# A change to a kernel

A Trainium2 kernel in raw Bass. Each change is traced through the code before it is run; then its result is given, and at the end why.

## The kernel

This version passes the check below. Parts that the changes do not touch are left out, as marked.

~~~python
from contextlib import ExitStack
import concourse.bass as bass
from concourse import mybir
ALU = mybir.AluOpType
ACT = mybir.ActivationFunctionType
AX = mybir.AxisListType
ET = mybir.EngineType
F16 = mybir.dt.float16
F32 = mybir.dt.float32
I32 = mybir.dt.int32
ABSMAX = bass.bass_isa.ReduceOp.absmax
ds = bass.ds
P = 128
# ... lines 14 to 16 left out
MASKED = -3.0e38
def ceil_div(a, b):
    return -(-a // b)
class Stage:
# ... lines 21 to 27 stand in the diff
        self.hidden_lo = [sem(f"{name}_hidden_lo_{c}") for c in range(chunks)]
        self.down = sem(f"{name}_down")
        self.taken = sem(f"{name}_taken")
def lora_moe_kernel(nc, x, cond, w_base, b_base, lora_a, lora_b, skill_gate, skill_up, skill_down,
                    shared_gate, shared_up, shared_down, out):
    B, S, C = x.shape
    E, R, _ = lora_a.shape
    F = shared_gate.shape[1]
# ... lines 36 to 38 left out
    TILE = 512
    TB = TILE // S
    NT = B * S // TILE
    SUB = TILE // P
    QB = P // S
    CHUNKS = F // P
    XRING = 4
    FIRST = 5
    LATER = NT - FIRST
    GROUP = 12
    GW = GROUP * S
    GQ = GW // P
    BLOCKS = (2 * B + E * (GROUP - 1)) // GROUP
    SLOTS = BLOCKS * GROUP
# ... lines 53 to 59 stand in the diff
            return ctx.enter_context(nc.sbuf_tensor(name, shape, dt))
        def psum(name, shape):
            return ctx.enter_context(nc.psum_tensor(name, shape, F32))
        def sem(name):
            return ctx.enter_context(nc.semaphore(name))
        expert_out = nc.dram_tensor("expert_out", [SLOTS, S, C], F32, kind="Internal").ap()
        ps_gate = psum("ps_gate", [P, 2, TILE])
        ps_up = psum("ps_up", [P, 2, TILE])
        ps_down = psum("ps_down", [P, 2, TILE])
        ps_misc = psum("ps_misc", [P, 2, TILE])
        ps_xt, ps_lora, ps_x1 = ps_gate, ps_up, ps_down
        ident = sb("ident", [P, P], F32)
# ... lines 72 to 80 left out
        quarter = sb("quarter", [P, QB], F32)
        block_slot = sb("block_slot", [1, BLOCKS, E - 1], F32)
# ... lines 83 to 87 left out
        ring = sb("ring", [P, XRING, SUB, C], F32)
        pair = sb("pair", [P, 2, TILE], F32)
        x1t = sb("x1t", [P, B * S], F32)
        x1s = sb("x1s", [P, B, 2, S], F16)
        w32 = sb("w32", [P, 3, E + 1, F], F32)
        w16 = sb("w16", [P, 3, (E + 1) * WSTRIDE], F16)
        base = sb("base", [P, FIRST, TILE], F32)
# ... lines 95 to 97 left out
        tmp_c = sb("tmp_c", [P, 16], F32)
# ... lines 99 to 102 left out
        ends = sb("ends", [P, E], F32)
# ... lines 104 to 109 left out
        dst_i = sb("dst_i", [1, SLOTS], I32)
        src_i = sb("src_i", [1, SLOTS], I32)
        exp_f = sb("exp_f", [1, BLOCKS], F32)
        exp_i = sb("exp_i", [1, BLOCKS], I32)
        slot_w = sb("slot_w", [P, BLOCKS * GQ], F32)
        peak = sb("peak", [P, 2, 4], F32)
        peak_all = sb("peak_all", [P, 2, 4], F32)
# ... lines 117 to 119 left out
        scale = sb("scale", [P, 2, 4], F32)
# ... lines 121 to 123 left out
        y_scale = sb("y_scale", [P, 2], F32)
        y_unit = sb("y_unit", [P, 2], F32)
        act_g = sb("act_g", [P, 2, TILE], F32)
        hid = sb("hid", [P, 2, TILE], F32)
        hid_hi = sb("hid_hi", [P, 2, CHUNKS, TILE], F16)
        hid_lo = sb("hid_lo", [P, 2, CHUNKS, TILE], F16)
        gathered = sb("gathered", [P, 2, GROUP, 2, S], F16)
# ... lines 131 to 136 stand in the diff
        x1_unit = pair
        slot_id = act_g[:, 0, 0:SLOTS]
        land_id = act_g[0:1, 1, 0:SLOTS]
        spare = ring[:].rearrange("p t q c -> p (t q c)")
        row_z, row_a, row_c = (spare[0:1, i * SLOTS:(i + 1) * SLOTS] for i in range(3))
        w_slot = spare[:, 3 * SLOTS:4 * SLOTS]
        cmp_b = spare[0:1, 4 * SLOTS:4 * SLOTS + BLOCKS * (E - 1)].rearrange(
# ... lines 144 to 147 left out
        gate_in, up_in, down_in = sem("gate_in"), sem("up_in"), sem("down_in")
# ... lines 149 to 155 left out
        maps_ready, rows_ps, rows_out, routed = (
            sem("maps_ready"), sem("rows_ps"), sem("rows_out"), sem("routed"))
        xt_ps, xt_out, lora_ps, lora_mixed, x1_ps, x1_out = (
            sem("xt_ps"), sem("xt_out"), sem("lora_ps"), sem("lora_mixed"), sem("x1_ps"),
            sem("x1_out"))
        peaks_a, peaks_b, peaks_all_a, peaks_all_b, scale_a, scale_b = (
            sem("peaks_a"), sem("peaks_b"), sem("peaks_all_a"), sem("peaks_all_b"),
            sem("scale_a"), sem("scale_b"))
        down_squares = sem("down_squares")
        x1_hi, x1_lo = sem("x1_hi"), sem("x1_lo")
# ... lines 166 to 173 stand in the diff
        x_dram = x.rearrange("b s c -> (b s) c").rearrange("(t q p) c -> t p q c", q=SUB, p=P)
        out_dram = out.rearrange("b s c -> (b s) c").rearrange("(t q p) c -> t p q c", q=SUB, p=P)
        rows_dram = expert_out[0:2 * B].rearrange("r s c -> (r s) c").rearrange(
            "(t q p) c -> t p q c", q=SUB, p=P)
        def values(engine, ap, least, most):
            _, v = nc.values_load_multi_w_load_instructions(
# ... lines 180 to 192 stand in the diff
        @block.sync
        def _(sp):
            sp.dma_start(cond_sb[:], cond).then_inc(cond_in, 16)
            sp.dma_start(wb_sb, w_base).then_inc(small_in, 16)
            sp.dma_start(la_sb, lora_a.rearrange("e r c -> (e r) c")).then_inc(small_in, 16)
            sp.dma_start(lb_sb.rearrange("o (e r) -> o e r", e=E), lora_b.rearrange("e o r -> o e r")).then_inc(small_in, 16)
            sp.dma_start(bias[:], b_base.rearrange("(o u) -> o u", u=1)).then_inc(small_in, 16)
            for r in range(XRING):
                sp.dma_start(ring[:, r], x_dram[r]).then_inc(x_in[r], 16)
            with sp.Fori(XRING, NT - XRING + 1, XRING) as t:
                for r in range(XRING):
                    sp.wait_ge(xt_ps, t - XRING + r + 1)
# ... lines 205 to 243 stand in the diff
            pe.wait_ge(consts, 1)
            pe.wait_ge(small_in, 64)
            pe.wait_ge(cond_in, 16)
            pe.transpose(ps_misc[:, 0, 0:P], wb_sb, ident[:])
            pe.transpose(ps_misc[:, 0, P:2 * P], la_sb, ident[:])
            pe.transpose(ps_misc[:, 0, 2 * P:3 * P], lb_sb, ident[:])
            pe.transpose(ps_misc[0:E, 0, 3 * P:4 * P], cond_sb[:], ident[:]).then_inc(small_tr, 1)
# ... lines 251 to 293 left out
            pe.matmul(ps_misc[0:1, 0, 0:SLOTS], b128_h[:], second_h[:], start=False, stop=True)
            pe.matmul(ps_misc[0:1, 1, 0:SLOTS], ones_h[:], below_h[:, 0], start=True, stop=True)
            pe.wait_ge(x1_out, NT)
            pe.matmul(ps_down[:, 1, 0:SLOTS], w_col[:, 0], slot1, start=True, stop=False)
# ... lines 298 to 339 stand in the diff
                return w16[:, kind, a:a + P]
# ... lines 341 to 386 stand in the diff
            def expert_block(k, j):
                par = (stage_b.parity + j) % 2
                first = isinstance(k, int) and k == 0
                if first:
                    now = values(ET.PE, exp_i[0:1, 0:1], 0, (E - 1) * WSTRIDE)[0]
# ... lines 392 to 421 stand in the diff
            act.dma_start(w32[:, 1, SHARED], shared_up).then_inc(shared_in, 16)
            act.dma_start(w32[:, 2, SHARED].rearrange("p (c h) -> p c h", c=CHUNKS),
                          shared_down.rearrange("(c p) h -> p c h", p=P)).then_inc(shared_in, 16)
            act.dma_start(w32[:, 2, 0:E].rearrange("p e (c h) -> p (e c) h", c=CHUNKS),
                          skill_down.rearrange("e (c p) h -> p (e c) h", p=P)).then_inc(down_in, 16)
            act.dma_start(w32[:, 0, 0:E], skill_gate.rearrange("e h i -> h e i")).then_inc(gate_in, 16)
            act.dma_start(w32[:, 1, 0:E], skill_up.rearrange("e h i -> h e i")).then_inc(up_in, 16)
# ... lines 429 to 444 left out
            def x_hi(t):
                split_hi(x1s[:, ds(t * TB, TB), 0], x1t[:, ds(t * TILE, TILE)].rearrange(
                    "p (b s) -> p b s", s=S), scale[:, 0, 0:1], x1_hi)
            def w_hi(kind, e, which, done):
                split_hi(w16[:, kind, ds(e * WSTRIDE, F)], w32[:, kind, ds(e, 1)].rearrange(
                    "p u f -> p (u f)"), scale[:, which, kind + 1:kind + 2], done)
            act.wait_ge(scale_a, 1)
            w_hi(0, SHARED, 0, ws_hi)
            x_hi(0)
# ... lines 454 to 460 stand in the diff
                elif not first:
                    act.wait_ge(st.hidden[CHUNKS + c - 2], k)
                elif prev is not None:
                    act.wait_ge(prev.hidden[CHUNKS + c - 2], prev.n)
                nc.scalar.activation(act_g[:, c % 2, 0:width], ps_gate[:, c % 2, 0:width],
                                     ACT.Gelu_apprx_tanh, scale=g_scale[:, which:which + 1]
                                     ).then_inc(st.gelu[c], 1)
            def hidden_hi(st, prev, k, c, par, width):
                act.wait_ge(st.hidden[c], k + 1)
                if c == 0:
                    if not isinstance(k, int) or k >= 2:
                        act.wait_ge(st.down, k - 1)
                    elif k == 0 and prev is not None:
# ... lines 474 to 510 stand in the diff
            chain = [0]
            def link(ins):
                chain[0] += 1
                ins.then_inc(dve_chain, 1)
                dve.wait_ge(dve_chain, chain[0])
# ... lines 516 to 613 left out
            def x_lo(t):
                b = ds(t * TB, TB)
                dve.wait_ge(x1_hi, t + 1)
                lo(x1s[:, b, 1], x1t[:, ds(t * TILE, TILE)].rearrange("p (b s) -> p b s", s=S),
                   scale[:, 0, 0:1], x1s[:, b, 0], x1_lo)
            def w_lo(kind, e, which, done):
                lo(w16[:, kind, ds(e * WSTRIDE + F, F)],
                   w32[:, kind, ds(e, 1)].rearrange("p u f -> p (u f)"),
                   scale[:, which, kind + 1:kind + 2], w16[:, kind, ds(e * WSTRIDE, F)], done)
            dve.wait_ge(ws_hi, 1)
            w_lo(0, SHARED, 0, ws_lo)
            x_lo(0)
            dve.wait_ge(ws_hi, 2)
            w_lo(1, SHARED, 0, ws_lo)
            dve.wait_ge(ws_hi, 3)
# ... lines 629 to 634 stand in the diff
                    dve.wait_ge(st.hidden_lo[c - 2], k + 1)
                elif not first:
                    dve.wait_ge(st.hidden_hi[CHUNKS + c - 2], k)
                    dve.wait_ge(st.hidden_lo[CHUNKS + c - 2], k)
                v.scalar_tensor_tensor(hid[:, c % 2, 0:width], ps_up[:, c % 2, 0:width],
                                       u_scale[:, which:which + 1], act_g[:, c % 2, 0:width],
                                       ALU.mult, ALU.mult).then_inc(st.hidden[c], 1)
            def hidden_lo(st, k, c, par, width):
                dve.wait_ge(st.hidden_hi[c], k + 1)
                v.tensor_tensor(hid_lo[:, par, c, 0:width], hid[:, c % 2, 0:width],
                                hid_hi[:, par, c, 0:width], ALU.subtract
                                ).then_inc(st.hidden_lo[c], 1)
            def stage_start(prev):
# ... lines 648 to 710 stand in the diff
                    ).then_inc(stage_b.taken, 1)
# ... lines 712 to 738 stand in the diff
            chain = [0]
            def link(ins):
                chain[0] += 1
                ins.then_inc(pool_chain, 1)
                pool.wait_ge(pool_chain, chain[0])
# ... lines 744 to 749 left out
            g.affine_select(out=adapter_rows[:], in_=adapter_rows[:], compare_op=ALU.is_ge, fill=0.0,
                            base=R - 1, pattern=[[-1, P]], channel_multiplier=R).then_inc(consts, 1)
# ... lines 752 to 771 left out
            link(g.affine_select(out=quarter[:], in_=quarter[:], compare_op=ALU.is_ge, fill=0.0,
                                 base=S - 1, pattern=[[S, QB]], channel_multiplier=-1))
# ... lines 774 to 777 left out
            link(g.tensor_scalar(below_h[:, 1], slot_id, pos[:, 1:2], None, ALU.is_gt))
            g.tensor_tensor(taken_h[:], slot1, slot2, ALU.add)
            g.tensor_copy(second_h[:], slot2)
            g.tensor_tensor(below_h[:, 0], below_h[:, 0], below_h[:, 1], ALU.add).then_inc(maps_ready, 1)
# ... lines 782 to 833 stand in the diff
        "L1_cond_shared_up", "L1_cond_shared_down"]
_OUT = ((128, 32, 128), "float32")
def kernel(**inputs):
# ... lines 837 to 852 left out
~~~

## The check

Each version is built for the chip and then run in the instruction-level simulator with its race detector on. The run must end, and the outputs must be finite and agree with the reference within bounds. A version can fail by a data race, a semaphore race, a deadlock, NaN or inf, wrong values, a read of memory that it has not written, or a refusal by the build. The simulator fills memory that was never written with NaN and refuses most reads of bytes that still belong to an earlier tile.

## Change 1, to the kernel above

~~~diff
--- before.py
+++ after.py
@@ -21,7 +21,8 @@
     def __init__(self, sem, name, n, chunks, parity):
         self.n, self.parity = n, parity
         self.last_parity = (parity + n - 1) % 2
-        self.gate_up = [sem(f"{name}_gate_up_{c}") for c in range(chunks)]
+        self.gate = [sem(f"{name}_gate_{c}") for c in range(chunks)]
+        self.up = [sem(f"{name}_up_{c}") for c in range(chunks)]
         self.gelu = [sem(f"{name}_gelu_{c}") for c in range(chunks)]
         self.hidden = [sem(f"{name}_hidden_{c}") for c in range(chunks)]
         self.hidden_hi = [sem(f"{name}_hidden_hi_{c}") for c in range(chunks)]
@@ -53,7 +54,10 @@
     FILLS = ceil_div(B, GROUP)
     LAND = 2 * B
     WSTRIDE = 2 * F
+    SP_SLOTS = GROUP - 2
     SHARED = E
+    FINALS = list(range(FIRST, NT)) + list(range(FIRST))
+    STORES = [FIRST] + list(range(FIRST)) + list(range(FIRST + 1, NT))
     assert FIRST % 2 == 1 and LATER % 2 == 1 and NT % XRING == 0 and GW % P == 0
     with ExitStack() as ctx:
         def sb(name, shape, dt):
@@ -131,6 +135,8 @@
         y_sb = sb("y_sb", [P, 2, GQ, C], F32)
         slot1 = hid[:, 0, 0:SLOTS]
         slot2 = hid[:, 1, 0:SLOTS]
+        back = w32[:].rearrange("p a e f -> p (a e f)")[:, 0:NT * 2 * TILE].rearrange(
+            "p (t h n) -> p t h n", h=2, n=TILE)
         x_scaled = y_sb[:].rearrange("p j q c -> p (j q c)")[:, 0:TILE]
         wb_sb, la_sb, lb_sb = (base[:, 2, i * P:i * P + P] for i in range(3))
         xt, mixed = pair, base[:, 0:2]
@@ -166,8 +172,8 @@
         ws_hi, ws_lo, we_hi, we_lo = sem("ws_hi"), sem("ws_lo"), sem("we_hi"), sem("we_lo")
         x1_unit_a, x1_unit_c = sem("x1_unit_a"), sem("x1_unit_c")
         slots_in, scattered = sem("slots_in"), [sem("scattered_0"), sem("scattered_1")]
-        back_in = [sem("back_in_0"), sem("back_in_1")]
-        back_sum, base_sum, stored = sem("back_sum"), sem("base_sum"), sem("stored")
+        back_in = [sem(f"back_in_{t}") for t in range(NT)]
+        back_sum, finished, stored = sem("back_sum"), sem("finished"), sem("stored")
         stage_a = Stage(sem, "first", FIRST, CHUNKS, 0)
         stage_b = Stage(sem, "block", BLOCKS, CHUNKS, (stage_a.last_parity + 1) % 2)
         stage_c = Stage(sem, "later", LATER, CHUNKS, (stage_b.last_parity + 1) % 2)
@@ -180,13 +186,22 @@
                 ap, engines=[engine], min_val=least, max_val=most,
                 skip_runtime_bounds_check_because="the routing gives values in these bounds")
             return v
-        def steps(e, n, step):
-            step(0, 0)
-            with e.Fori(1, n - 1 if n % 2 else n - 2, 2) as k:
-                step(k, 1)
-                step(k + 1, 0)
-            if n % 2 == 0:
-                step(n - 1, 1)
+        def steps(e, n, step, peel=2):
+            for k in range(peel):
+                step(k, k % 2)
+            turns = (n - peel) // 2
+            with e.Fori(peel, peel + 2 * turns - 1, 2) as k:
+                step(k, 0)
+                step(k + 1, 1)
+            if n % 2:
+                step(n - 1, 0)
+        def scatter(e, engine, k, j, first, count):
+            rows = values(engine, dst_i[0:1, ds(k * GROUP + first, count)], 0, SLOTS - 1)
+            e.wait_ge(stage_b.taken, k + 1)
+            for i in range(count):
+                q, part = divmod(first + i, QB)
+                e.dma_start(expert_out[ds(rows[i], 1)].rearrange("u s c -> (u s) c"),
+                            y_sb[S * part:S * part + S, j, q]).then_inc(scattered[j], 16)
         def share(n, i, of):
             return range(n * i // of, n * (i + 1) // of)
         block = ctx.enter_context(nc.Block())
@@ -205,39 +220,18 @@
                     sp.dma_start(ring[:, r], x_dram[ds(t + r, 1)].rearrange("u p q c -> p (u q) c")
                                  ).then_inc(x_in[r], 16)
             sp.wait_ge(routed, 1)
-            def scatter(k, j):
-                for a in range(0, GROUP, QB):
-                    rows = values(ET.SP, dst_i[0:1, ds(k * GROUP + a, QB)], 0, SLOTS - 1)
-                    if a == 0:
-                        sp.wait_ge(stage_b.taken, k + 1)
-                    for i in range(QB):
-                        sp.dma_start(
-                            expert_out[ds(rows[i], 1)].rearrange("u s c -> (u s) c"),
-                            y_sb[S * i:S * i + S, j, a // QB]).then_inc(scattered[j], 16)
-            steps(sp, BLOCKS, scatter)
+            steps(sp, BLOCKS, lambda k, j: scatter(sp, ET.SP, k, j, 0, SP_SLOTS))
             for j in range(2):
                 sp.wait_ge(scattered[j], 16 * BLOCKS // 2 * GROUP)
-            def fetch(t, j):
-                if 2 <= t < FIRST + 2:
-                    sp.wait_ge(base_sum, t - 1)
-                elif t >= 2:
-                    sp.wait_ge(stored, 16 * (t - 1))
+            for t in FINALS:
                 for h in range(2):
-                    sp.dma_start(ring[:, 2 * j + h],
-                                 rows_dram[h * NT + t]
-                                 ).then_inc(back_in[j], 16)
-            fetch(0, 0)
-            fetch(1, 1)
-            for t in range(NT):
-                if t < FIRST:
-                    sp.wait_ge(base_sum, t + 1)
-                    sp.dma_start(out_dram[t], base[:, t].rearrange("p (q c) -> p q c", q=SUB)
-                                 ).then_inc(stored, 16)
-                else:
-                    sp.wait_ge(stage_c.taken, t - FIRST + 1)
-                    sp.dma_start(out_dram[t], ring[:, 2 * (t % 2)]).then_inc(stored, 16)
-                if t + 2 < NT:
-                    fetch(t + 2, t % 2)
+                    sp.dma_start(back[:, t, h].rearrange("p (q c) -> p q c", q=SUB),
+                                 rows_dram[h * NT + t]).then_inc(back_in[t], 16)
+            for n, t in enumerate(STORES):
+                sp.wait_ge(finished, n + 1)
+                done = base[:, t] if t < FIRST else back[:, t, 0]
+                sp.dma_start(out_dram[t], done.rearrange("p (q c) -> p q c", q=SUB)
+                             ).then_inc(stored, 16)
             sp.wait_ge(stored, 16 * NT)
         @block.tensor
         def _(pe):
@@ -298,42 +292,38 @@
             pe.matmul(ps_down[:, 1, 0:SLOTS], w_col[:, 1], slot2, start=False, stop=True
                       ).then_inc(rows_ps, 1)
             def gate_up(st, prev, k, c, weights, moving):
-                first = isinstance(k, int) and k == 0
-                if c >= 2:
-                    pe.wait_ge(st.hidden[c - 2], k + 1)
-                elif not first:
-                    pe.wait_ge(st.hidden[CHUNKS + c - 2], k)
-                elif prev is not None:
-                    pe.wait_ge(prev.hidden[CHUNKS + c - 2], prev.n)
                 x_hi, x_lo, width = moving
-                for kind, bank in ((0, ps_gate), (1, ps_up)):
+                for kind, bank, reads, last, done in (
+                        (0, ps_gate, st.gelu, prev and prev.gelu, st.gate),
+                        (1, ps_up, st.hidden, prev and prev.hidden, st.up)):
+                    if c >= 2:
+                        pe.wait_ge(reads[c - 2], k + 1)
+                    elif not isinstance(k, int) or k > 0:
+                        pe.wait_ge(reads[CHUNKS + c - 2], k)
+                    elif prev is not None:
+                        pe.wait_ge(last[CHUNKS + c - 2], prev.n)
                     w_hi, w_lo = weights(kind, c * P), weights(kind, F + c * P)
                     o = bank[:, c % 2, 0:width]
                     pe.matmul(o, w_hi, x_hi, start=True, stop=False)
                     pe.matmul(o, w_hi, x_lo, start=False, stop=False)
-                    mm = pe.matmul(o, w_lo, x_hi, start=False, stop=True)
-                mm.then_inc(st.gate_up[c], 1)
-            def down(st, k, par, subs, weights, with_x1, last_sub):
-                if 0 in subs:
-                    for c in range(CHUNKS):
-                        pe.wait_ge(st.hidden_hi[c], k + 1)
-                        pe.wait_ge(st.hidden_lo[c], k + 1)
-                    if with_x1 is not None:
-                        pe.wait_ge(with_x1, k + 1)
-                for q in subs:
+                    pe.matmul(o, w_lo, x_hi, start=False, stop=True).then_inc(done[c], 1)
+            def down(st, k, par, c, weights, subs):
+                pe.wait_ge(st.hidden_hi[c], k + 1)
+                pe.wait_ge(st.hidden_lo[c], k + 1)
+                w_hi = weights(2, c * P)
+                for q in range(subs):
                     o = ps_down[:, par, q * P:q * P + P]
-                    for c in range(CHUNKS):
-                        h_hi = hid_hi[:, par, c, q * P:q * P + P]
-                        h_lo = hid_lo[:, par, c, q * P:q * P + P]
-                        w_hi, w_lo = weights(2, c * P), weights(2, F + c * P)
-                        pe.matmul(o, h_hi, w_hi, start=(c == 0), stop=False)
-                        pe.matmul(o, h_hi, w_lo, start=False, stop=False)
-                        mm = pe.matmul(o, h_lo, w_hi, start=False,
-                                       stop=(c == CHUNKS - 1 and with_x1 is None))
-                    if with_x1 is not None:
-                        mm = pe.matmul(o, x1_unit[:, par, q * P:q * P + P], ident[:],
-                                       start=False, stop=True)
-                if last_sub in subs:
+                    pe.matmul(o, hid_hi[:, par, c, q * P:q * P + P], w_hi,
+                              start=(c == 0 and q == 0), stop=False, skip_group_check=True)
+                    pe.matmul(o, hid_lo[:, par, c, q * P:q * P + P], w_hi,
+                              start=False, stop=False, skip_group_check=True)
+                w_lo = weights(2, F + c * P)
+                last = c == CHUNKS - 1
+                for q in range(subs):
+                    mm = pe.matmul(ps_down[:, par, q * P:q * P + P],
+                                   hid_hi[:, par, c, q * P:q * P + P], w_lo, start=False,
+                                   stop=last and st is stage_b, skip_group_check=True)
+                if last and st is stage_b:
                     mm.then_inc(st.down, 1)
             def shared_weights(kind, at):
                 a = SHARED * WSTRIDE + at
@@ -341,46 +331,31 @@
             def expert_weights(offset):
                 return lambda kind, at: w16[:, kind, at:][:, ds(offset, P)]
             def tile_moving(t):
-                xs = x1s[:, ds(t * TB, TB)]
+                xs = x1s[:, t * TB:t * TB + TB]
                 return xs[:, :, 0], xs[:, :, 1], TILE
             def block_moving(par):
                 return gathered[:, par, :, 0], gathered[:, par, :, 1], GW
-            def shared_down(st, k, par, subs, with_x1):
-                down(st, k, par, subs, shared_weights, with_x1, SUB - 1)
-            def block_down(k, par, subs, offset):
-                st = stage_b
-                weights = expert_weights(offset)
-                for c in range(CHUNKS):
-                    pe.wait_ge(st.hidden_hi[c], k + 1)
-                    pe.wait_ge(st.hidden_lo[c], k + 1)
-                    w_hi = weights(2, c * P)
-                    for q in subs:
-                        o = ps_down[:, par, q * P:q * P + P]
-                        pe.matmul(o, hid_hi[:, par, c, q * P:q * P + P], w_hi,
-                                  start=(c == 0 and q == 0), stop=False, skip_group_check=True)
-                        pe.matmul(o, hid_lo[:, par, c, q * P:q * P + P], w_hi,
-                                  start=False, stop=False, skip_group_check=True)
-                    w_lo = weights(2, F + c * P)
-                    for q in subs:
+            def shared_down(st, k, par, c, x1_ready):
+                down(st, k, par, c, shared_weights, SUB)
+                if c == CHUNKS - 1:
+                    pe.wait_ge(x1_ready, k + 1)
+                    for q in range(SUB):
                         mm = pe.matmul(ps_down[:, par, q * P:q * P + P],
-                                       hid_hi[:, par, c, q * P:q * P + P], w_lo, start=False,
-                                       stop=(c == CHUNKS - 1), skip_group_check=True)
-                mm.then_inc(st.down, 1)
+                                       x1_unit[:, par, q * P:q * P + P], ident[:],
+                                       start=False, stop=True, skip_group_check=True)
+                    mm.then_inc(st.down, 1)
             pe.wait_ge(ws_hi, 3)
             pe.wait_ge(ws_lo, 3)
-            def first_tile(k, j):
-                par = (stage_a.parity + j) % 2
+            for k in range(FIRST):
+                par = (stage_a.parity + k) % 2
                 pe.wait_ge(x1_hi, k + 1)
                 pe.wait_ge(x1_lo, k + 1)
-                m = tile_moving(k)
-                for c in range(CHUNKS):
-                    gate_up(stage_a, None, k, c, shared_weights, m)
-                    if c in (1, 2) and not (isinstance(k, int) and k == 0):
-                        subs = range(SUB // 2) if c == 1 else range(SUB // 2, SUB)
-                        shared_down(stage_a, k - 1, 1 - par, subs, x1_unit_a)
-                if isinstance(k, int):
-                    pe.wait_ge(rows_out, 1)
-            steps(pe, FIRST, first_tile)
+                for c in range(CHUNKS):
+                    gate_up(stage_a, None, k, c, shared_weights, tile_moving(k))
+                    if k == 1 and c == 0:
+                        pe.wait_ge(rows_out, 1)
+                    if k > 0:
+                        shared_down(stage_a, k - 1, 1 - par, c, x1_unit_a)
             pe.wait_ge(we_hi, 3 * E)
             pe.wait_ge(we_lo, 3 * E)
             pe.wait_ge(routed, 1)
@@ -392,30 +367,26 @@
                 else:
                     last, now = values(ET.PE, exp_i[0:1, ds(k - 1, 2)], 0, (E - 1) * WSTRIDE)
                 pe.wait_ge(slots_in, k + 1)
-                m = block_moving(par)
-                for c in range(CHUNKS):
-                    gate_up(stage_b, stage_a, k, c, expert_weights(now), m)
-                    if first and c in (1, 2):
-                        subs = range(SUB // 2) if c == 1 else range(SUB // 2, SUB)
-                        shared_down(stage_a, FIRST - 1, 1 - par, subs, x1_unit_a)
-                    if not first and c == 2:
-                        block_down(k - 1, 1 - par, range(GQ), last)
+                for c in range(CHUNKS):
+                    gate_up(stage_b, stage_a, k, c, expert_weights(now), block_moving(par))
+                    if first:
+                        shared_down(stage_a, FIRST - 1, 1 - par, c, x1_unit_a)
+                    else:
+                        down(stage_b, k - 1, 1 - par, c, expert_weights(last), GQ)
             steps(pe, BLOCKS, expert_block)
-            def later_tile(k, j):
-                par = (stage_c.parity + j) % 2
-                m = tile_moving(k + FIRST)
-                first = isinstance(k, int) and k == 0
-                if first:
-                    last = values(ET.PE, exp_i[0:1, BLOCKS - 1:BLOCKS], 0, (E - 1) * WSTRIDE)[0]
-                for c in range(CHUNKS):
-                    gate_up(stage_c, stage_b, k, c, shared_weights, m)
-                    if first and c == 2:
-                        block_down(BLOCKS - 1, 1 - par, range(GQ), last)
-                    if not first and c in (1, 2):
-                        subs = range(SUB // 2) if c == 1 else range(SUB // 2, SUB)
-                        shared_down(stage_c, k - 1, 1 - par, subs, x1_unit_c)
-            steps(pe, LATER, later_tile)
-            shared_down(stage_c, LATER - 1, stage_c.last_parity, range(SUB), x1_unit_c)
+            last = values(ET.PE, exp_i[0:1, BLOCKS - 1:BLOCKS], 0, (E - 1) * WSTRIDE)[0]
+            for k in range(LATER):
+                par = (stage_c.parity + k) % 2
+                for c in range(CHUNKS):
+                    gate_up(stage_c, stage_b, k, c, shared_weights, tile_moving(k + FIRST))
+                    if k > 0:
+                        shared_down(stage_c, k - 1, 1 - par, c, x1_unit_c)
+                    elif c < 2:
+                        for d in (2 * c, 2 * c + 1):
+                            down(stage_b, BLOCKS - 1, 1 - par, d, expert_weights(last), GQ)
+            pe.wait_ge(finished, 1)
+            for c in range(CHUNKS):
+                shared_down(stage_c, LATER - 1, stage_c.last_parity, c, x1_unit_c)
         @block.scalar
         def _(act):
             act.dma_start(w32[:, 0, SHARED], shared_gate).then_inc(shared_in, 16)
@@ -454,7 +425,7 @@
             w_hi(1, SHARED, 0, ws_hi)
             w_hi(2, SHARED, 0, ws_hi)
             def gelu(st, prev, k, c, width, which):
-                act.wait_ge(st.gate_up[c], k + 1)
+                act.wait_ge(st.gate[c], k + 1)
                 first = isinstance(k, int) and k == 0
                 if c >= 2:
                     act.wait_ge(st.hidden[c - 2], k + 1)
@@ -474,37 +445,49 @@
                         act.wait_ge(prev.down, prev.n - 1)
                 nc.scalar.activation(hid_hi[:, par, c, 0:width], hid[:, c % 2, 0:width], ACT.Copy
                                      ).then_inc(st.hidden_hi[c], 1)
-            def units(st, prev, k, j, width, which):
-                par = (st.parity + j) % 2
-                for c in range(CHUNKS):
-                    gelu(st, prev, k, c, width, which)
+            def x1_in_units(st, k, par, t, done):
+                if k >= 2:
+                    act.wait_ge(st.down, k - 1)
+                nc.scalar.activation(x1_unit[:, par], x1t[:, t * TILE:t * TILE + TILE], ACT.Copy,
+                                     scale=y_unit[:, 0:1]).then_inc(done, 1)
+            UNITS = FIRST * CHUNKS
+            for k in range(FIRST):
+                par = (stage_a.parity + k) % 2
+                for c in range(CHUNKS):
+                    n = k * CHUNKS + c
+                    gelu(stage_a, None, k, c, TILE, 0)
                     if c >= 1:
-                        hidden_hi(st, prev, k, c - 1, par, width)
-                hidden_hi(st, prev, k, CHUNKS - 1, par, width)
-            def x1_in_units(st, prev, k, par, t, done):
-                if not isinstance(k, int) or k >= 2:
-                    act.wait_ge(st.down, k - 1)
-                nc.scalar.activation(x1_unit[:, par], x1t[:, ds(t * TILE, TILE)], ACT.Copy,
-                                     scale=y_unit[:, 0:1]).then_inc(done, 1)
-            def first_tile_start(k, j):
-                units(stage_a, None, k, j, TILE, 0)
-                x1_in_units(stage_a, None, k, (stage_a.parity + j) % 2, k, x1_unit_a)
-            x_hi(1)
-            x_hi(2)
-            for k in range(FIRST):
-                first_tile_start(k, k % 2)
-                x_hi(k + NT - FIRST)
-                if k == 2:
-                    act.wait_ge(scale_b, 1)
-                    act.wait_ge(down_squares, 1)
-                if k >= 2:
-                    for n in share(3 * E, k - 2, FIRST - 2):
-                        w_hi(n % 3, n // 3, 1, we_hi)
-            steps(act, BLOCKS, lambda k, j: units(stage_b, stage_a, k, j, GW, 1))
-            def later_tile(k, j):
-                units(stage_c, stage_b, k, j, TILE, 0)
-                x1_in_units(stage_c, stage_b, k, (stage_c.parity + j) % 2, k + FIRST, x1_unit_c)
-            steps(act, LATER, later_tile)
+                        hidden_hi(stage_a, None, k, c - 1, par, TILE)
+                    if n % 2 == 0 and n // 2 + 1 < NT:
+                        x_hi(n // 2 + 1)
+                    if n == 4:
+                        act.wait_ge(scale_b, 1)
+                        act.wait_ge(down_squares, 1)
+                    if n >= 4:
+                        for i in share(3 * E, n - 4, UNITS - 4):
+                            w_hi(i % 3, i // 3, 1, we_hi)
+                hidden_hi(stage_a, None, k, CHUNKS - 1, par, TILE)
+            def expert_block(k, j):
+                par = (stage_b.parity + j) % 2
+                for c in range(CHUNKS):
+                    gelu(stage_b, stage_a, k, c, GW, 1)
+                    if c >= 1:
+                        hidden_hi(stage_b, stage_a, k, c - 1, par, GW)
+                    if c == 2 and not (isinstance(k, int) and k < 2):
+                        scatter(act, ET.Activation, k - 2, j, SP_SLOTS, GROUP - SP_SLOTS)
+                hidden_hi(stage_b, stage_a, k, CHUNKS - 1, par, GW)
+            steps(act, BLOCKS, expert_block, 4)
+            for k in range(LATER):
+                par = (stage_c.parity + k) % 2
+                x1_in_units(stage_c, k, par, k + FIRST, x1_unit_c)
+                for c in range(CHUNKS):
+                    gelu(stage_c, stage_b, k, c, TILE, 0)
+                    if c >= 1:
+                        hidden_hi(stage_c, stage_b, k, c - 1, par, TILE)
+                    if k == 0 and c in (1, 3):
+                        b = BLOCKS - 2 + c // 2
+                        scatter(act, ET.Activation, b, b % 2, SP_SLOTS, GROUP - SP_SLOTS)
+                hidden_hi(stage_c, stage_b, k, CHUNKS - 1, par, TILE)
         @block.vector
         def _(dve):
             v = nc.vector
@@ -629,6 +612,7 @@
             w_lo(2, SHARED, 0, ws_lo)
             def hidden(st, k, c, width, which):
                 dve.wait_ge(st.gelu[c], k + 1)
+                dve.wait_ge(st.up[c], k + 1)
                 first = isinstance(k, int) and k == 0
                 if c >= 2:
                     dve.wait_ge(st.hidden_hi[c - 2], k + 1)
@@ -648,63 +632,79 @@
                 for c in range(CHUNKS - 2, CHUNKS):
                     dve.wait_ge(prev.hidden_hi[c], prev.n)
                     dve.wait_ge(prev.hidden_lo[c], prev.n)
-            def units(st, k, j, width, which, own_lo, between):
-                par = (st.parity + j) % 2
-                for c in range(CHUNKS):
-                    hidden(st, k, c, width, which)
-                    if c >= 1 and own_lo:
-                        hidden_lo(st, k, c - 1, par, width)
-                    if c == 2 and between is not None:
-                        between()
-                if own_lo:
-                    hidden_lo(st, k, CHUNKS - 1, par, width)
             def take_base(k, par):
                 dve.wait_ge(stage_a.down, k + 1)
                 v.tensor_scalar(base[:, ds(k, 1)].rearrange("p u n -> p (u n)"), ps_down[:, par],
                                 y_scale[:, 0:1], None, ALU.mult).then_inc(stage_a.taken, 1)
-            units(stage_a, 0, 0, TILE, 0, False, lambda: x_lo(1))
-            x_lo(2)
-            dve.wait_ge(down_squares, 1)
-            root = peak[:, 1, 3:4].bitcast(I32)
-            link(v.tensor_scalar(root, tmp_c[:, 15:16].bitcast(I32), 1, None, ALU.arith_shift_right))
-            v.tensor_scalar(root, root, float(127 << 22), None, ALU.add)
-            dve.wait_ge(gate_in, 16)
-            dve.wait_ge(up_in, 16)
-            v.tensor_reduce(peak[:, 1, 2:3], w32[:, 1, 0:E].rearrange("p e f -> p (e f)"), AX.X,
-                            ALU.max, apply_absolute_value=True)
-            v.tensor_reduce(peak[:, 1, 1:2], w32[:, 0, 0:E].rearrange("p e f -> p (e f)"), AX.X,
-                            ALU.max, apply_absolute_value=True)
-            v.tensor_copy(peak[:, 1, 0:1], peak_all[:, 0, 0:1]).then_inc(peaks_b, 1)
-            units(stage_a, 1, 1, TILE, 0, False, lambda: take_base(0, stage_a.parity))
-            dve.wait_ge(maps_ready, 1)
-            dve.wait_ge(rows_out, 1)
-            link(v.tensor_scalar(row_c, row_z, 512.0, None, ALU.add))
-            link(v.scalar_tensor_tensor(row_c, row_z, 0.0, row_c, ALU.is_lt, ALU.mult))
-            link(v.scalar_tensor_tensor(row_a, row_z, 0.0, row_a, ALU.is_ge, ALU.mult))
-            link(v.tensor_tensor(dst_i[:], row_c, row_a, ALU.add))
-            link(v.tensor_scalar(src_i[:], dst_i[:], B - 1, None, ALU.bitwise_and))
-            link(v.tensor_tensor(cmp_b, block_slot[:], ends[0:1, 0:E - 1].rearrange(
-                "p (u e) -> p u e", u=1).broadcast_to([1, BLOCKS, E - 1]), ALU.is_ge))
-            link(v.tensor_reduce(exp_f[:], cmp_b, AX.X, ALU.add))
-            link(v.tensor_scalar(exp_i[:], exp_f[:], float(WSTRIDE), None, ALU.mult))
-            dve.wait_ge(peaks_all_b, 1)
-            scales(1, scale_b)
-            link(v.tensor_tensor(
-                w_slot.rearrange("p (n j) -> p n j", j=QB), w_slot.rearrange("p (n j) -> p n j", j=QB),
-                quarter[:].rearrange("p (u j) -> p u j", u=1).broadcast_to([P, BLOCKS * GQ, QB]),
-                ALU.mult))
-            link(v.tensor_reduce(slot_w[:], w_slot.rearrange("p (n j) -> p n j", j=QB), AX.X, ALU.add))
-            v.tensor_scalar(slot_w[:], slot_w[:], y_scale[:, 1:2], None, ALU.mult).then_inc(routed, 1)
-            for k in range(2, FIRST):
+            def x1_in_units(k, par):
+                if k >= 2:
+                    dve.wait_ge(stage_a.down, k - 1)
+                v.tensor_scalar(x1_unit[:, par], x1t[:, k * TILE:k * TILE + TILE], y_unit[:, 0:1],
+                                None, ALU.mult).then_inc(x1_unit_a, 1)
+            def experts_peaks():
+                dve.wait_ge(down_squares, 1)
+                root = peak[:, 1, 3:4].bitcast(I32)
+                link(v.tensor_scalar(root, tmp_c[:, 15:16].bitcast(I32), 1, None,
+                                     ALU.arith_shift_right))
+                v.tensor_scalar(root, root, float(127 << 22), None, ALU.add)
+                dve.wait_ge(gate_in, 16)
+                dve.wait_ge(up_in, 16)
+                for kind in (1, 0):
+                    v.tensor_reduce(peak[:, 1, kind + 1:kind + 2],
+                                    w32[:, kind, 0:E].rearrange("p e f -> p (e f)"), AX.X,
+                                    ALU.max, apply_absolute_value=True)
+                v.tensor_copy(peak[:, 1, 0:1], peak_all[:, 0, 0:1]).then_inc(peaks_b, 1)
+            def slot_tables():
+                link(v.tensor_scalar(row_c, row_z, 512.0, None, ALU.add))
+                link(v.scalar_tensor_tensor(row_c, row_z, 0.0, row_c, ALU.is_lt, ALU.mult))
+                link(v.scalar_tensor_tensor(row_a, row_z, 0.0, row_a, ALU.is_ge, ALU.mult))
+                link(v.tensor_tensor(dst_i[:], row_c, row_a, ALU.add))
+                link(v.tensor_scalar(src_i[:], dst_i[:], B - 1, None, ALU.bitwise_and))
+            def block_tables():
+                link(v.tensor_tensor(cmp_b, block_slot[:], ends[0:1, 0:E - 1].rearrange(
+                    "p (u e) -> p u e", u=1).broadcast_to([1, BLOCKS, E - 1]), ALU.is_ge))
+                link(v.tensor_reduce(exp_f[:], cmp_b, AX.X, ALU.add))
+                link(v.tensor_scalar(exp_i[:], exp_f[:], float(WSTRIDE), None, ALU.mult))
+                link(v.tensor_tensor(
+                    w_slot.rearrange("p (n j) -> p n j", j=QB),
+                    w_slot.rearrange("p (n j) -> p n j", j=QB),
+                    quarter[:].rearrange("p (u j) -> p u j", u=1).broadcast_to([P, BLOCKS * GQ, QB]),
+                    ALU.mult))
+                link(v.tensor_reduce(slot_w[:], w_slot.rearrange("p (n j) -> p n j", j=QB), AX.X,
+                                     ALU.add))
+                v.tensor_scalar(slot_w[:], slot_w[:], y_scale[:, 1:2], None, ALU.mult
+                                ).then_inc(routed, 1)
+            UNITS = FIRST * CHUNKS
+            for k in range(FIRST):
                 par = (stage_a.parity + k) % 2
-                units(stage_a, k, k % 2, TILE, 0, False, lambda: take_base(k - 1, 1 - par))
-                mine = share(3 * E, k - 2, FIRST - 2)
-                dve.wait_ge(we_hi, mine.stop)
-                for n in mine:
-                    w_lo(n % 3, n // 3, 1, we_lo)
+                for c in range(CHUNKS):
+                    n = k * CHUNKS + c
+                    hidden(stage_a, k, c, TILE, 0)
+                    if n == 0:
+                        experts_peaks()
+                    if n == 1:
+                        x_lo(1)
+                        dve.wait_ge(peaks_all_b, 1)
+                        scales(1, scale_b)
+                    if n == 2:
+                        dve.wait_ge(maps_ready, 1)
+                        slot_tables()
+                    if n == 3:
+                        x_lo(2)
+                        block_tables()
+                    if c == 0 and k >= 2:
+                        take_base(k - 2, par)
+                    if c == 1:
+                        x1_in_units(k, par)
+                    if n >= 5:
+                        mine = share(3 * E, n - 5, UNITS - 5)
+                        dve.wait_ge(we_hi, mine.stop)
+                        for i in mine:
+                            w_lo(i % 3, i // 3, 1, we_lo)
             def take_block(k, j, par):
                 dve.wait_ge(stage_b.down, k + 1)
-                dve.wait_ge(scattered[j], (k - j) * (8 * GROUP))
+                if not isinstance(k, int) or k >= 2:
+                    dve.wait_ge(scattered[j], (k - j) * (8 * GROUP))
                 v.tensor_tensor(y_sb[:, j], ps_down[:, par, 0:GW].rearrange(
                     "p (q c) -> p q c", q=GQ), slot_w[:, ds(k * GQ, GQ)].rearrange(
                         "p (q u) -> p q u", u=1).broadcast_to([P, GQ, C]), ALU.mult
@@ -712,27 +712,41 @@
             stage_start(stage_a)
             def expert_block(k, j):
                 par = (stage_b.parity + j) % 2
-                if isinstance(k, int) and k == 0:
-                    between = lambda: take_base(FIRST - 1, 1 - par)
-                else:
-                    between = lambda: take_block(k - 1, 1 - j, 1 - par)
-                units(stage_b, k, j, GW, 1, True, between)
-            steps(dve, BLOCKS, expert_block)
+                for c in range(CHUNKS):
+                    hidden(stage_b, k, c, GW, 1)
+                    if c >= 1:
+                        hidden_lo(stage_b, k, c - 1, par, GW)
+                    elif isinstance(k, int) and k < 2:
+                        take_base(FIRST - 2 + k, par)
+                    else:
+                        take_block(k - 2, j, par)
+                hidden_lo(stage_b, k, CHUNKS - 1, par, GW)
+            steps(dve, BLOCKS, expert_block, 4)
             def take_out(k, par):
                 dve.wait_ge(stage_c.down, k + 1)
                 dve.wait_ge(back_sum, k + 1)
-                tile = ring[:, 2 * ((FIRST + k) % 2)].rearrange("p q c -> p (q c)")
+                tile = back[:, FIRST + k, 0]
                 v.scalar_tensor_tensor(tile, ps_down[:, par], y_scale[:, 0:1], tile, ALU.mult,
-                                       ALU.add).then_inc(stage_c.taken, 1)
+                                       ALU.add).then_inc(finished, 1)
             stage_start(stage_b)
             for k in range(LATER):
                 par = (stage_c.parity + k) % 2
-                if k == 0:
-                    between = lambda: take_block(BLOCKS - 1, (BLOCKS - 1) % 2, 1 - par)
-                else:
-                    between = lambda: take_out(k - 1, 1 - par)
-                units(stage_c, k, k % 2, TILE, 0, True, between)
-            take_out(LATER - 1, stage_c.last_parity)
+                for c in range(CHUNKS):
+                    hidden(stage_c, k, c, TILE, 0)
+                    if c >= 1:
+                        hidden_lo(stage_c, k, c - 1, par, TILE)
+                    if k == 0 and c in (0, 2):
+                        b = BLOCKS - 2 + c // 2
+                        take_block(b, b % 2, (stage_b.parity + b) % 2)
+                    if k >= 2 and c == 2:
+                        take_out(k - 2, par)
+                hidden_lo(stage_c, k, CHUNKS - 1, par, TILE)
+            for t in range(FIRST):
+                dve.wait_ge(back_sum, LATER + t + 1)
+                v.tensor_tensor(base[:, t], base[:, t], back[:, t, 0], ALU.add
+                                ).then_inc(finished, 1)
+            for k in range(LATER - 2, LATER):
+                take_out(k, (stage_c.parity + k) % 2)
         @block.gpsimd
         def _(pool):
             g = nc.gpsimd
@@ -782,52 +796,55 @@
             pool.wait_ge(peaks_a, NT + 2)
             g.partition_all_reduce(peak_all[:, 0], peak[:, 0], P, ABSMAX).then_inc(peaks_all_a, 1)
             pool.wait_ge(scale_a, 1)
+            UNITS = FIRST * CHUNKS
+            XLO_UNITS = (3, 5, 7, 9, 11)
+            def x_lo(t):
+                pool.wait_ge(x1_lo, t)
+                link(g.tensor_tensor(x_scaled, x1t[:, t * TILE:t * TILE + TILE],
+                                     scale[:, 0, 0:1].broadcast_to([P, TILE]), ALU.mult))
+                pool.wait_ge(x1_hi, t + 1)
+                b = slice(t * TB, t * TB + TB)
+                g.tensor_tensor(x1s[:, b, 1], x_scaled.rearrange("p (b s) -> p b s", s=S),
+                                x1s[:, b, 0], ALU.subtract).then_inc(x1_lo, 1)
+            def gather(k, par, first, count):
+                src = values(ET.Pool, src_i[0:1, ds(k * GROUP + first, count)], 0, B - 1)
+                for i in range(count):
+                    cp = g.tensor_copy(
+                        gathered[:, par, first + i].rearrange("p h s -> p (h s)"),
+                        x1s[:, ds(src[i], 1)].rearrange("p u h s -> p (u h s)"))
+                if first + count == GROUP:
+                    cp.then_inc(slots_in, 1)
             for k in range(FIRST):
                 par = (stage_a.parity + k) % 2
-                t = k + NT - FIRST
-                for c in range(CHUNKS):
+                for c in range(CHUNKS):
+                    n = k * CHUNKS + c
                     pool.wait_ge(stage_a.hidden_hi[c], k + 1)
                     g.tensor_tensor(hid_lo[:, par, c], hid[:, c % 2], hid_hi[:, par, c], ALU.subtract
                                     ).then_inc(stage_a.hidden_lo[c], 1)
-                    if c == 0:
-                        link(g.tensor_tensor(x_scaled, x1t[:, t * TILE:t * TILE + TILE],
-                                             scale[:, 0, 0:1].broadcast_to([P, TILE]), ALU.mult))
-                    if c == 1:
-                        pool.wait_ge(x1_hi, t + 1)
-                        pool.wait_ge(x1_lo, t)
-                        b = slice(t * TB, t * TB + TB)
-                        g.tensor_tensor(x1s[:, b, 1], x_scaled.rearrange("p (b s) -> p b s", s=S),
-                                        x1s[:, b, 0], ALU.subtract).then_inc(x1_lo, 1)
-                if k == 1:
-                    pool.wait_ge(peaks_b, 1)
-                    g.partition_all_reduce(peak_all[:, 1], peak[:, 1], P, ABSMAX
-                                           ).then_inc(peaks_all_b, 1)
-            pool.wait_ge(routed, 1)
-            pool.wait_ge(x1_lo, NT)
-            pool.wait_ge(x1_hi, NT)
-            def gather(k, j):
-                par = (stage_b.parity + j) % 2
+                    if n == 0:
+                        pool.wait_ge(peaks_b, 1)
+                        g.partition_all_reduce(peak_all[:, 1], peak[:, 1], P, ABSMAX
+                                               ).then_inc(peaks_all_b, 1)
+                    if n in XLO_UNITS:
+                        x_lo(3 + XLO_UNITS.index(n))
+                    if n == UNITS - 4:
+                        pool.wait_ge(routed, 1)
+                        pool.wait_ge(x1_hi, NT)
+                        pool.wait_ge(x1_lo, NT)
+                    if UNITS - 4 <= n < UNITS - 1:
+                        a = (n - UNITS + 4) * QB
+                        gather(0, stage_b.parity, a, QB)
+            def gather_block(k, j):
+                if isinstance(k, int) and k == 0:
+                    return
                 if not isinstance(k, int) or k >= 2:
-                    pool.wait_ge(stage_b.gate_up[CHUNKS - 1], k - 1)
-                for a in range(0, GROUP, QB):
-                    src = values(ET.Pool, src_i[0:1, ds(k * GROUP + a, QB)], 0, B - 1)
-                    for i in range(QB):
-                        cp = g.tensor_copy(
-                            gathered[:, par, a + i].rearrange("p h s -> p (h s)"),
-                            x1s[:, ds(src[i], 1)].rearrange("p u h s -> p (u h s)"))
-                cp.then_inc(slots_in, 1)
-            steps(pool, BLOCKS, gather)
-            def sums(t, j):
-                pool.wait_ge(back_in[j], (t - j + 2) * 16)
-                y0, y1 = (ring[:, 2 * j + h].rearrange("p q c -> p (q c)") for h in range(2))
-                if t < FIRST:
-                    link(g.tensor_tensor(y0, y0, y1, ALU.add))
-                    g.tensor_tensor(base[:, t], base[:, t], y0, ALU.add).then_inc(base_sum, 1)
-                else:
-                    g.tensor_tensor(y0, y0, y1, ALU.add).then_inc(back_sum, 1)
-            pool.wait_ge(stage_a.taken, FIRST)
-            for t in range(NT):
-                sums(t, t % 2)
+                    pool.wait_ge(stage_b.up[CHUNKS - 1], k - 1)
+                gather(k, (stage_b.parity + j) % 2, 0, GROUP)
+            steps(pool, BLOCKS, gather_block)
+            for t in FINALS:
+                pool.wait_ge(back_in[t], 2 * 16)
+                g.tensor_tensor(back[:, t, 0], back[:, t, 0], back[:, t, 1], ALU.add
+                                ).then_inc(back_sum, 1)
     return nc
 _INS = ["x", "cond_8", "L0_cond_W_base", "L0_cond_b_base", "L0_cond_As", "L0_cond_Bs",
         "L1_cond_skill_gate", "L1_cond_skill_up", "L1_cond_skill_down", "L1_cond_shared_gate",
~~~

### Trace

1. The diff, in order.
 - Stage: `gate_up` becomes `gate` and `up`.
 - Constants: SP_SLOTS=10, FINALS=[5,6,7,0..4], STORES=[5,0..4,6,7].
 - `back` is a new view over w32.
 - Semaphores: `back_in[t]` per tile; `finished` replaces `base_sum`.
 - `steps` gains `peel`; `scatter` is shared by SP and ACT.
 - SP: 10 rows per block, all fetches, then stores.
 - PE: split gate/up waits, down interleaved per chunk, `rows_out` wait moved, `finished` wait added.
 - ACT: x_hi and w_hi spread over units, two scatter rows per block, x1_unit only in stage_c.
 - DVE: waits `up`; tables, x1_unit (stage_a), w_lo spread; takes are two tiles or blocks late; final sums.
 - Pool: x_lo in units 3,5,7,9,11; first gather early; sums into `back`.

2. Numbers. B=128, S=32, C=128 give NT=8, TB=16, QB=4, GW=384, GQ=3, LATER=3. `for d in (2 * c, 2 * c + 1)` with c<2 fits CHUNKS=4. E is not printed; E=8 gives BLOCKS=344//12=28, even, and is used below. `back` needs 8192 floats of 3·9·512=13824: it fits.

3. `steps`, n=28. Peel 2: static 0,1; `Fori(2, 27, 2)` covers 2..27 in pairs. Peel 4: `Fori(4, 27, 2)` covers 4..27. Every j equals k%2 and no block is missed.

4. PSUM gate/up banks. In the stages `ps_gate[:, c%2]` is read only by gelu, and its rewrite waits `reads[c-2]` ≥ k+1, or gelu[c+2] ≥ k. In the stages `ps_up` is read only by `hidden`, with the matching wait. Stage changes use `last[...]` ≥ prev.n. DVE gains `dve.wait_ge(st.up[c], k + 1)`, so it cannot read ps_up early. Closed.

5. Accumulation bits. Only c=0, q=0 has start=True. It clears the whole bank's bits, and q=1..3 then overwrite where bits are clear, as the Trainium skill's PSUM page states. Both down banks are separate, so no open group is cleared. Closed.

6. Can down overwrite ps_down before its late take? down(k) runs in PE iteration k+1 and reuses the bank of k-2. take(k-2) is on DVE in iteration k after hidden(k,0), so hidden_hi[0] alone does not cover it. But gate_up(k+1,0) first waits hidden[2] ≥ k+1, and hidden(k,2) follows the take on DVE's FIFO. Covered.
 Stage borders: take_base(3), bank 1, is in block 0; down(block 0), bank 1, comes after hidden[2] ≥ 1. take_base(4), bank 0, is in block 1. Block 26 (bank 1) is taken at stage_c k=0 c=0, block 27 (bank 0) at c=2; shared_down(c,0) and (c,1) follow hidden[2] ≥ 1 and ≥ 2. shared_down(c,2) in bank 1 needs take_out(0): `pe.wait_ge(finished, 1)`, whose first increment is take_out(0). Closed.

7. Hidden buffers. hidden_hi(k,0) waits down ≥ k-1. At block 1 there is no useful down wait; ACT has passed gate[0] ≥ 2, which PE reaches only after block 0's shared_down(4), and matmuls complete in order. The same holds for stage_c k=1. gathered: `stage_b.up[CHUNKS - 1]` ≥ k-1, and up comes after gate. Closed.

8. x1_unit. DVE writes par at c=1; k≥2 waits down ≥ k-1, so the last reader of that half is done. PE waits x1_unit_a ≥ k+1 per tile. For k=0 pair also held xt, read by PE before gate_up; DVE has waited up[0]. ACT's stage_c write comes after gate waits of block 27, past all stage_a reads; k=2 waits stage_c.down ≥ 1. Who orders y_unit for DVE? The `scales` lines are left out; ACT formerly read it with scale_a as its printed gate, and hidden(0,0) on DVE depends on gelu, which follows scale_a. Closed on printed lines.

9. Removed `dve.wait_ge(rows_out, 1)`. Who writes row_z? The source is PSUM, so Pool is excluded. All ACT code from gelu on is printed and has no such read, so an ACT evacuation precedes gelu(0,0), which DVE waits for on a FIFO engine. A DVE evacuation precedes experts_peaks, whose `link` waits on a later DVE completion. Either case is ordered. PE keeps the wait before its first ps_down write. The evacuation line itself is left out.

10. Stage_a cycles. x_hi(t) is at ACT n=2(t-1). Pool's x_lo(3) at n=3 waits x1_hi ≥ 4, made at ACT n=4. That unit needs gelu(1,0), hence gate_up(1,0) with x1_lo ≥ 2 (DVE n=1) and hidden[2] ≥ 1; Pool has already released hidden_lo[3]. n=5,7,9,11 have the same shape with ACT n+1, whose needs are hid_lo's up to the one Pool issues first in unit n. x1_lo ≥ 3 comes from DVE n=3.
 peaks_b: DVE n=0, Pool n=0, DVE n=1, scale_b, ACT n=4. Forward only.
 w_lo against w_hi: after ACT n the count is 24(n-3)//16; DVE n wants 24(n-4)//15. n=5: 3 and 1. n=8: 7 and 6. n=18: 22 and 22. n=19: 24 and 24. Never ahead, and ACT unit n needs only hidden(n-1). Closed.

11. Early gather: n=16,17,18 copy slots 0,4,8 onward, after routed, x1_hi 8, x1_lo 8. Only first+count=12 increments slots_in, once; block 0 then returns. Block 1 uses the other half. x_scaled in y_sb is last read at n=11, long before take_block(0), ordered by hidden_lo.

12. Scatter. SP sends rows 0..9, ACT 10,11: q=2, part=2,3. ACT at block k c=2 sends block k-2; DVE took it after hidden(k,0), before hidden(k,1), which ACT already required. The dst_i register load precedes the `taken` wait, but gate waits carry PE's routed wait. take_block(4) wants scattered[0] ≥ 4·96=384, two blocks of 192, and block 4's DMAs come after the take, so only full counts meet it. Blocks 26 and 27 go at stage_c c=1 and c=3, after takes at c=0 and c=2; take 27 wants 26·96=2496, blocks 1..25. No cycle. SP's final wait is 16·14·12=2688 on each.

13. `back` over w32. Last readers are w_hi and w_lo; SP writes after all scatters, which follow DVE takes, and DVE waited `we_hi` at 24 before the block takes. Pool sums in FINALS order: back_sum 1..3 are tiles 5,6,7, then 0..4, matching `LATER + t + 1`. `finished`: take_out(0)→tile 5, base 0..4, then tiles 6,7, equal to STORES. take_out(0) at k=2 has bank par 1, the bank of stage_c tile 0. Rows unwritten by scatter are no different in kind: all 12·28 slots are still sent.

14. Resources. Semaphores grow by 12 for the stages and 6 for back_in, less one or so; printed names stay under the 256 on the core, of which some are reserved. Value loads per call rise to 10 and 12, but totals (SP 40, Pool 48) do not exceed the former 48. ACT on HWDGE for DMA is legal. SBUF does not grow.

15. Weighing. No fault was found. The riskiest access is the take of ps_down, two tiles or blocks late, against the next down in that bank; gate_up's wait on `reads[CHUNKS + c - 2]` closes it, and `finished` ≥ 1 closes the last. What remains open is in left-out lines (rows evacuation, `scales`) and register use. The forecast is a pass.

Verdict before the run: it passes the check (chance of passing: 82 in 100).

### Result

The version passed the check.

## Why change 1 passed

A near version failed with a data race:

~~~text
PsumBankConflict: PSUM bank conflict (core 0): PE WRITE(ps_down) and the earlier DVE READ(ps_down) both use PSUM bank 5, partitions 0-31, and nothing orders them: the earlier instruction is DVE instruction #436 and engine PE is only synchronized with DVE instructions through #435.
[cut]
~~~

From that version to this one:

~~~diff
--- before.py
+++ after.py
@@ -385,4 +385,5 @@
                         for d in (2 * c, 2 * c + 1):
                             down(stage_b, BLOCKS - 1, 1 - par, d, expert_weights(last), GQ)
+            pe.wait_ge(finished, 1)
             for c in range(CHUNKS):
                 shared_down(stage_c, LATER - 1, stage_c.last_parity, c, x1_unit_c)
@@ -738,5 +739,5 @@
                         b = BLOCKS - 2 + c // 2
                         take_block(b, b % 2, (stage_b.parity + b) % 2)
-                    if k >= 2 and c == 1:
+                    if k >= 2 and c == 2:
                         take_out(k - 2, par)
                 hidden_lo(stage_c, k, CHUNKS - 1, par, TILE)
~~~

The tightest place is the last `shared_down`. Stage_c tile 2 has the same parity as tile 0, so PE rewrites `ps_down[:, 1]`, which is PSUM bank 5, while `take_out(0)` must still read tile 0 there.

No later `gate_up` supplies a `hidden` wait. The matmul for c=0 waits only for `hidden_hi[0]` and `hidden_lo[0]` at 3.

In the near version `take_out(0)` ran at c == 1, directly after `hidden_lo(st, k, c - 1, par, TILE)` for chunk 0. The message fits: PE is synchronized through DVE #435, likely that `hidden_lo`, and the unordered read is #436, likely `take_out(0)`.

This version adds `pe.wait_ge(finished, 1)`. The first increment of `finished` comes from `take_out(0)` itself, so PE writes after the read. It cannot block for ever: `take_out(0)` needs `stage_c.down` at 1, which PE has already issued, and a `back_sum` that needs nothing later from PE.

Moving the take to c == 2 orders nothing by itself, because it places the read still later on DVE.

The rule is in the message, and the Trainium skill's PSUM page agrees: two engines in one bank and quadrant must be ordered. On a chip the near version could raise a collision (not run).

The trace in hindsight. Steps 6 and 13 decided it: tiles 0 and 2 of stage_c share bank par 1, and `finished` at 1 comes from `take_out(0)`.

Step 14 is false in "less one or so": the stages add 12 semaphores, `back_in` adds 6, and `finished` replaces `base_sum` one for one, so growth is exactly 18.

Step 9 rests on an inference about the left-out evacuation of the routing rows, and step 8 on the left-out `scales` lines. E=8, and so 28 blocks, was assumed in step 2.

The pass settles, for the simulator, the doubts about rows, `scales` and registers. It settles nothing for the chip.

To carry over. When evacuation of a double-buffered PSUM bank is delayed, check the final write after the loop separately, because the wait that protected each earlier reuse came from the next iteration's work. Find a wait there whose increment comes from the reading instruction or a later compute instruction on its engine.
